# A change to a kernel

A Trainium2 kernel in Tile. Each change is traced through the code before it is run; then its result is given, and at the end why.

## The inputs

From the reference program:

~~~python
kernel_name = 'mk_gnn_ffn_d1_gnn_r8_1ae234'
~~~

The reference program's inputs, by name, type and shape:

~~~text
x: float32 [6250, 512]
src: int32 [100000]
dst: int32 [100000]
edge_attr_8: float32 [100000, 8]
L0_gnn_Wq: float32 [512, 512]
L0_gnn_bq: float32 [512]
L0_gnn_Wk: float32 [512, 512]
L0_gnn_bk: float32 [512]
L0_gnn_Wv: float32 [512, 512]
L0_gnn_bv: float32 [512]
L0_gnn_Wo: float32 [512, 512]
L0_gnn_bo: float32 [512]
L0_ffn_Wa: float32 [3, 160, 160]
L0_ffn_ba: float32 [3, 160]
L0_ffn_Ws: float32 [3, 160, 160]
L0_ffn_bs: float32 [3, 160]
~~~

## The kernel

This version passes the check below. Parts that the changes do not touch are left out, as marked.

~~~python
import math
from contextlib import ExitStack
import concourse.bass as bass
import concourse.tile as tile
from concourse import mybir
from concourse.ap import dram_disjoint_views
from concourse._compat import with_exitstack
F32 = mybir.dt.float32
I32 = mybir.dt.int32
AF = mybir.ActivationFunctionType
OP = mybir.AluOpType
AX = mybir.AxisListType
ET = mybir.EngineType
PSUM = bass.MemoryType.PSUM
DRAM = bass.MemoryType.DRAM
P = 128
# ... lines 17 to 19 left out
LOB = 17
OFF = 2048
LOM = (1 << LOB) - 1
ROW = 9
GB = 4
TK = 256
LA = 6
CAP = [34] + [25, 24, 23, 22, 21, 21, 20, 20, 20, 19, 19, 19] + [18] * 5 + [17] * 4 + [16] * 5 \
    + [15] * 5 + [14] * 4 + [13] * 4 + [12] * 3 + [11] * 3 + [10, 9, 8]
PART = 12
CG = 16
# ... lines 31 to 34 left out
):
    nc = tc.nc
    N, D = x.shape
    E = src.shape[0]
    H = edge_attr.shape[1]
    DK = D // H
    KC = D // P
    GE = Wa.shape[1]
    assert D == 512 and H == 8 and GE == 160
    NB = -(-N // P)
    NP = NB * P
    CE = -(-E // P)
    REM = E - (P - 1) * CE
    LO = 1024
# ... lines 49 to 52 left out
    LASTR = N - (NB - 1) * P
    const = ctx.enter_context(tc.tile_pool(name="const", bufs=1))
    dram = ctx.enter_context(tc.tile_pool(name="dram", bufs=1, space=DRAM))
    def ctile(shape, name, dt=F32, pool=const):
        return pool.tile(shape, dt, tag=name, name=name)
    iota_i = ctile([P, P], "iota_i", I32)
    nc.gpsimd.iota(iota_i, pattern=[[1, P]], base=0, channel_multiplier=0)
    part_i = ctile([P, 1], "part_i", I32)
    nc.gpsimd.iota(part_i, pattern=[[0, 1]], base=0, channel_multiplier=1)
    iota = ctile([P, P], "iota")
    nc.vector.tensor_copy(iota, iota_i)
    part = ctile([P, 1], "part")
    nc.vector.tensor_copy(part, part_i)
    ident = ctile([P, P], "ident")
    nc.vector.tensor_scalar(ident, iota, part, None, op0=OP.is_equal)
# ... lines 68 to 70 left out
    xx_d = ctile([NP, 2 * D], "xx_d", pool=dram)
# ... lines 72 to 77 left out
    nid = ctile([P, NB], "nid", I32)
# ... lines 79 to 81 left out
    def gather(dst_t, table, idx):
        nc.gpsimd.indirect_dma_start(
            out=dst_t, out_offset=None, in_=table,
            in_offset=bass.IndirectOffsetOnAxis(ap=idx, axis=0))
# ... lines 86 to 108 left out
    nc.gpsimd.iota(wgt_i, pattern=[[0, 4], [-1, 16]], base=16, channel_multiplier=0)
# ... lines 110 to 121 left out
    def sort_all(bufs, nh, nl, sgn, alt, psum, tick):
# ... lines 123 to 136 left out
        for d in range(1, nh.bit_length()):
            for j0 in range(0, nj, 4):
                j1 = min(j0 + 4, nj)
                pt = psum.tile([P, 4 * P], F32, tag="st", name="st")
# ... lines 141 to 143 left out
                nc.vector.tensor_tensor(
                    hv[1 - cur][:, j0 * nh:j1 * nh].rearrange("p (j h) -> p j h", h=nh),
                    pt[:, :(j1 - j0) * nh].rearrange("p (j h) -> p j h", h=nh),
                    sgn[:, d - 1, None, :nh].to_broadcast([P, j1 - j0, nh]), op=OP.mult)
# ... lines 148 to 153 left out
            for j0 in range(0, nj, 4):
                j1 = min(j0 + 4, nj)
                pt = psum.tile([P, 4 * P], F32, tag="st", name="st")
                for j in range(j0, j1):
                    nc.tensor.transpose(pt[:nh, (j - j0) * P:(j - j0 + 1) * P],
                                        hv[cur][:, j * nh:(j + 1) * nh], ident)
                nc.vector.tensor_copy(lv[1 - cur][:, j0 * P:j1 * P], pt[:nh, :(j1 - j0) * P])
# ... lines 161 to 165 left out
                tick()
        return lv[cur]
    with tc.tile_pool(name="sort", bufs=1, side="right") as sp, \
            tc.tile_pool(name="node", bufs=1, side="right") as wp, \
# ... lines 170 to 192 stand in the diff
        alt = ctile([P, 1], "alt", pool=sp)
        nc.vector.tensor_scalar(alt, alt_i, -2.0, 1.0, op0=OP.mult, op1=OP.add)
        gray = ctile([P, P], "gray", I32, pool=sp)
        nc.vector.tensor_scalar(gray, iota_i, 1, None, op0=OP.logical_shift_right)
        nc.vector.tensor_tensor(gray, gray, iota_i, op=OP.bitwise_xor)
        sgn = ctile([P, 7, P], "sgn", pool=sp)
        bit = ctile([P, 7, P], "bit", I32, pool=sp)
# ... lines 200 to 202 left out
        nc.vector.tensor_scalar(sgn, bit, -2.0, 1.0, op0=OP.mult, op1=OP.add)
        SG = 7
        NG = -(-NB // SG)
        xts = {}
        mean, rstd, shft = [ctile([P, NG * SG], nm, pool=wp) for nm in ("mean", "rstd", "shft")]
        if NB * P > N:
            nc.gpsimd.memset(rstd, 1.0)
            nc.gpsimd.memset(mean, 0.0)
        def nrows(b):
            return min(P, N - b * P)
        def load_x(b):
            xts[b] = np2.tile([P, D], F32, tag="xt", name="xt", bufs=3 * SG)
            nc.sync.dma_start(xts[b][:nrows(b)], x[b * P:b * P + nrows(b)])
        for b in range(SG):
            load_x(b)
# ... lines 218 to 234 stand in the diff
            g0, g1 = g * SG, min(g * SG + SG, NB)
            nc.scalar.activation(rstd[:, g0:g1], rstd[:, g0:g1], AF.Sqrt, bias=eps, scale=1.0 / D)
        def group_rstd(g):
            g0, g1 = g * SG, min(g * SG + SG, NB)
            nc.vector.reciprocal(rstd[:, g0:g1], rstd[:, g0:g1])
            nc.vector.tensor_tensor(shft[:, g0:g1], mean[:, g0:g1], rstd[:, g0:g1], op=OP.mult)
# ... lines 241 to 247 stand in the diff
        def turn(b, xn):
            r = nrows(b)
            pt = nps.tile([P, KC, P], F32, tag="tr", name="tr")
            for c in range(KC):
                nc.tensor.transpose(pt[:, c, :r], xn[:r, c * P:(c + 1) * P], ident[:r, :r])
            xnT = np2.tile([P, KC, P], F32, tag="xnT", name="xnT", bufs=3)
            nc.scalar.copy(xnT[:, :, :r], pt[:, :, :r])
            return xnT
        def node_work():
            xn, xnT = {}, {}
            group_rstd(0)
            for b in range(3):
                xn[b] = norm(b)
            xnT[0] = turn(0, xn.pop(0))
            yield
            seen = SG
            loaded = 2 * SG
            for b in range(NB):
                r = nrows(b)
# ... lines 267 to 273 stand in the diff
                        nc.tensor.matmul(pm[:r], xnT[b][:, c, :r], wkv[nm_][:, c, :],
                                         start=(c == 0), stop=(i == 1 and c == KC - 1))
                        if c < KC - 1 or i == 0:
                            yield
                    if i == 0:
                        nc.tensor.matmul(pm[:r], row1[:, :r], bkr, start=False, stop=True)
                        yield
                    nc.scalar.copy(kvt[:r, i * D:(i + 1) * D], pm[:r])
                nc.sync.dma_start(kv_d[b * P:b * P + r], kvt[:r])
                del xnT[b]
                if b + 3 < NB:
                    xn[b + 3] = norm(b + 3)
                for _ in range(3 if seen < b + 2 * SG else 1):
                    if seen < NB:
                        stats(seen)
                        if seen % SG == SG - 1 or seen == NB - 1:
                            group_sd(seen // SG)
# ... lines 291 to 293 left out
                            loaded += 1
                if b == 3:
                    group_rstd(1)
                elif (b + 6) % SG == 0 and 2 <= (b + 6) // SG < NG:
# ... lines 298 to 310 stand in the diff
                nc.gpsimd.memset(dt_, 0)
            nc.sync.dma_start(bt[:P - 1, :c1 - c0], full[:, c0:c1])
            nc.sync.dma_start(dt_[:P - 1, :c1 - c0], dfull[:, c0:c1])
            if last:
                r0 = (P - 1) * CE + c0
                nc.sync.dma_start(bt[P - 1:, :last], edge_attr[r0:r0 + last].rearrange(
                    "(p c) h -> p c h", p=1))
                nc.sync.dma_start(dt_[P - 1:, :last], dst[r0:r0 + last].rearrange(
# ... lines 319 to 325 stand in the diff
        def other_work():
            zr = ctile([P, 2 * D], "zr", pool=wp)
            nc.gpsimd.memset(zr, 0.0)
            if N < NP:
                nc.sync.dma_start(xx_d[N:], zr[:NP - N])
            nc.sync.dma_start(rec_d[0:1, :], zr[0:1, :ROW])
            yield
            chunks = list(range(0, CE, CB))
            cur = load_edges(chunks[0])
            for i in range(6):
# ... lines 336 to 354 stand in the diff
            nc.sync.dma_start(bvt, on_all(bv, 0, D))
            nc.sync.dma_start(bqr, bq.rearrange("(o n) -> o n", o=1))
            nc.sync.dma_start(bor, bo.rearrange("(o n) -> o n", o=1))
            wns = [load_step(s, w) for s, w in enumerate((Wa, Ws))]
            for s, (w, b_) in enumerate(((Wa, ba), (Ws, bs))):
                for p_ in range(2):
                    c = 2 * s + p_
                    cl = slice(c * R2, (c + 1) * R2)
                    with nc.allow_non_contiguous_dma(reason="a few columns of small matrices"):
                        for f0, col in ((0, 0), (2, 35)):
                            fr = slice(4 * p_ + f0, 4 * p_ + f0 + 2)
# ... lines 366 to 371 left out
                        nc.sync.dma_start(w2[cl, NC4, 2 * c:2 * c + 2], wc[P:])
                        for l, bt in ((0, b0), (1, b1)):
                            bc = b_[l].rearrange("(p n) -> p n", n=1)
                            nc.sync.dma_start(bt[:, c:c + 1], bc[:P])
# ... lines 376 to 382 stand in the diff
                for ic, (i0, ni) in enumerate(((0, P), (P, R2))):
                    nc.tensor.transpose(pt[ic][:ni, :P], wn[:, 0, i0:i0 + ni], ident)
                    nc.tensor.transpose(pt[ic][:ni, P:GE], wn[:R2, 1, i0:i0 + ni], ident[:R2, :R2])
                nc.scalar.copy(w1mm[s], pt[0][:, :P])
                for p_ in range(2):
                    c = 2 * s + p_
                    cl = slice(c * R2, (c + 1) * R2)
                    nc.scalar.copy(w1ml[c][:, cl], pt[0][:, P:GE])
                    nc.scalar.copy(w1lm[c][cl, :], pt[1][:R2, :P])
                    nc.scalar.copy(w1ll[cl, cl], pt[1][:R2, P:GE])
                yield
        for b in range(SG):
            stats(b)
        group_sd(0)
        nodes, others = node_work(), other_work()
        count = [0]
        def tick(units=1.2, other=True):
            count[0] += 1
            if count[0] > 12:
                a, b = int((count[0] - 1) * units), int(count[0] * units)
                for _ in range(b - a):
                    next(nodes, None)
            if other and count[0] % 3 == 0:
# ... lines 406 to 411 stand in the diff
        nc.vector.tensor_copy(F0, F0i)
        dg = ctile([P, P], "dg", pool=sp)
        nc.vector.tensor_scalar(dg, ident, F0, None, op0=OP.mult)
        ones = ctile([P, P], "ones", pool=sp)
        nc.gpsimd.memset(ones, 1.0)
        pF = sps.tile([P, 4 * P], F32, tag="st", name="pF")
        nc.tensor.matmul(pF[:, :P], ones, dg, start=True, stop=True)
        Fr = ctile([P, P], "Fr", pool=sp)
        nc.vector.tensor_copy(Fr, pF[:, :P])
        nn_i = ctile([P, NB], "nn_i", I32, pool=sp)
        nc.gpsimd.iota(nn_i, pattern=[[P, NB]], base=OFF, channel_multiplier=1)
        nn = ctile([P, NB], "nn", pool=sp)
        nc.vector.tensor_copy(nn, nn_i)
        skey = ctile([P, NB], "skey", I32, pool=sp)
        nc.vector.tensor_scalar(skey, nn_i, LOB, None, op0=OP.logical_shift_left)
# ... lines 427 to 433 stand in the diff
        nc.vector.tensor_scalar(rowf, rowf, -1.0, 0.0, op0=OP.add, op1=OP.max)
        row_i = ctile([P, NB], "row_i", I32, pool=sp)
        nc.vector.tensor_copy(row_i, rowf)
# ... lines 437 to 443 stand in the diff
            tick(1.3)
        Pn = ctile([P, 64], "Pn", pool=sp)
        nc.gpsimd.memset(Pn, float(E + NP))
        nc.vector.scalar_tensor_tensor(Pn[:, :NB], rowf, float(LO), cnt, op0=OP.mult, op1=OP.add)
        pP = sps.tile([P, 4 * P], F32, tag="st", name="pP")
        nc.tensor.transpose(pP[:64, :P], Pn, ident)
        nc.tensor.transpose(pP[:NB, P:P + 1], Pn[0:1, 1:NB + 1], ident[0:1, 0:1])
        PT = ctile([64, P + 1], "PT", pool=sp)
        nc.vector.tensor_copy(PT[:, :P], pP[:64, :P])
        nc.vector.tensor_copy(PT[:NB, P:], pP[:NB, P:P + 1])
        dgT = ctile([64, P], "dgT", pool=sp)
        nc.vector.tensor_tensor(dgT[:NB], PT[:NB, 1:], PT[:NB, :P], op=OP.subtract)
        nc.vector.tensor_scalar(dgT[:NB], dgT[:NB], -1.0, None, op0=OP.add)
        dgT_i = ctile([64, P], "dgT_i", I32, pool=sp)
        nc.vector.tensor_copy(dgT_i[:NB], dgT[:NB])
        nc.sync.dma_start(deg_d.rearrange("(b p) -> b p", p=P), dgT_i[:NB])
        k2 = [ctile([P, P], f"k2{i}", pool=sp) for i in range(2)]
        nc.vector.memset(k2[0], float(64 * (LOM + 1)))
        nc.vector.tensor_scalar(dgT[:NB], dgT[:NB], 63.0, -1.0, op0=OP.min, op1=OP.mult)
        nc.vector.tensor_scalar(dgT[:NB], dgT[:NB], 63.0, float(LOM + 1), op0=OP.add, op1=OP.mult)
        nc.vector.tensor_tensor(k2[0][:NB], dgT[:NB], PT[:NB, :P], op=OP.add)
        srt2 = sort_all(k2, 64, P, sgn, alt, sps, lambda: tick(0.3))
        pT = sps.tile([P, 4 * P], F32, tag="st", name="pT")
        nc.tensor.transpose(pT[:, :64], srt2, ident[:64, :64])
        pk_i = ctile([P, 64], "pk_i", I32, pool=sp)
# ... lines 469 to 471 left out
        cap = ctile([1, NB], "cap", pool=sp)
        for c in sorted(set(CAP)):
            bl = [b for b in range(NB) if CAP[b] == c]
            nc.gpsimd.memset(cap[:, bl[0]:bl[-1] + 1], float(c))
        dm_i = ctile([1, NB], "dm_i", I32, pool=sp)
        nc.vector.tensor_scalar(dm_i, pk_i[0:1, :NB], LOB, None, op0=OP.logical_shift_right)
        dm = ctile([1, NB], "dm", pool=sp)
        nc.vector.tensor_scalar(dm, dm_i, -1.0, 63.0, op0=OP.mult, op1=OP.add)
        ov = ctile([1, 1], "ov", pool=sp)
# ... lines 481 to 492 stand in the diff
        kgi = kg.bitcast(I32)
        fl = ap_.tile([P, first + C], I32, tag="fl" + t, name="fl", bufs=min(nbuf, 2))
        nc.vector.tensor_scalar(fl, kgi, LOB, None, op0=OP.logical_shift_right)
        if ids is not None:
            nc.vector.tensor_copy(f0, fl[:, 0:1])
            nc.vector.tensor_scalar(ids, fl[:, 0:1], float(-OFF), None, op0=OP.add)
        neg = ap_.tile([P, C], F32, tag="neg" + t, name="neg", bufs=nbuf)
        nc.vector.tensor_scalar(neg, fl[:, first:], f0, NEG, op0=OP.not_equal, op1=OP.mult)
        eid = ap_.tile([P, C], I32, tag="eid" + t, name="eid", bufs=nbuf)
        nc.vector.tensor_scalar(eid, kgi[:, first:], LOM, None, op0=OP.bitwise_and)
        return neg, eid
    def softmax(lg, rec, neg, m0, den0):
        n = lg.shape[1]
        nc.vector.scalar_tensor_tensor(lg, lg, SCALE, rec[:, :, 1:], op0=OP.mult, op1=OP.add)
        nc.vector.tensor_tensor(lg, lg, neg[:, :, None].to_broadcast([P, n, H]), op=OP.add)
        m = ap_.tile([P, H], F32, tag="m", name="m", bufs=3)
        nc.vector.tensor_reduce(m, lg.rearrange("p c h -> p h c"), AX.X, OP.max)
        if m0 is None:
# ... lines 511 to 513 left out
        nc.vector.tensor_tensor(lg, lg, m[:, None, :].to_broadcast([P, n, H]), op=OP.subtract)
        nc.scalar.activation(lg, lg, AF.Exp)
        den = ap_.tile([P, H], F32, tag="den", name="den", bufs=3)
        nc.vector.tensor_reduce(den, lg.rearrange("p c h -> p h c"), AX.X, OP.add)
        cor = None
        if m0 is not None:
            cor = ap_.tile([P, H], F32, tag="cor", name="cor")
            nc.vector.tensor_tensor(cor, m0, m, op=OP.subtract)
            nc.scalar.activation(cor, cor, AF.Exp)
            nc.vector.tensor_tensor(den0, den0, cor, op=OP.mult)
            nc.vector.tensor_tensor(den, den, den0, op=OP.add)
        return m, den, cor
    def heads(t):
        return t.rearrange("p (h d) -> p h d", h=H)
    def add_to(y, p_y, cor):
        nc.vector.tensor_tensor(y, y, cor[:, :, None].to_broadcast([P, H, DK]), op=OP.mult)
        nc.vector.tensor_tensor(y, y, heads(p_y), op=OP.add)
    def divide(y, sums, den):
        some = ap_.tile([P, 1], F32, tag="some", name="some")
        nc.vector.tensor_scalar(some, den[:, 0:1], 0.5, None, op0=OP.is_gt)
        nc.vector.tensor_scalar(den, den, 0.5, None, op0=OP.max)
        nc.vector.reciprocal(den, den)
        nc.vector.tensor_tensor(
            y, sums, den[:, :, None].to_broadcast([P, H, DK]), op=OP.mult)
        nc.vector.scalar_tensor_tensor(y, heads(bvt), some, y, op0=OP.mult, op1=OP.add)
    def scatter(dst_t, src_t, idx, rows):
# ... lines 540 to 558 stand in the diff
        nc.vector.tensor_reduce(
            dot[:, s:s + n, :], k.rearrange("p s (h d) -> p s h d", h=H), AX.X, OP.add)
    def weigh(kvt, n, p, s, on_act):
        v = kvt[:, :n, D:].rearrange("p s (h d) -> p s h d", h=H)
        if on_act:
            for i in range(n):
                for h in range(H):
                    nc.scalar.mul(v[:, i, h], v[:, i, h], p[:, s + i, h:h + 1])
# ... lines 567 to 590 stand in the diff
                                       op0=OP.mult, op1=OP.mult)
        s1 = o2.tile([P, GB], F32, tag="s1", name="s1", bufs=2)
        nc.vector.tensor_scalar(s1[:, :n], sd[:, :n], 1.0, None, op0=OP.add)
        xn = o2.tile([P, GB, P], F32, tag="xn", name="xn")
# ... lines 595 to 603 stand in the diff
            op0=OP.is_gt, op1=OP.mult)
        nm = o2.tile([P, GB, 4], F32, tag="nm", name="nm")
        nc.vector.tensor_reduce(
            nm[:, :n], sc[:, :n].rearrange("p j (q k) -> p j q k", q=4), AX.X, OP.max)
        nz = o2.tile([P, GB, 4], F32, tag="nz", name="nz")
        nc.vector.tensor_scalar(nz[:, :n], nm[:, :n], 0.0, None, op0=OP.is_gt)
        nc.vector.tensor_scalar(nm[:, :n], nm[:, :n], -1.0, 16.0, op0=OP.mult, op1=OP.add)
        ft = o2.tile([P, GB, 2, 4], F32, tag="ft", name="ft")
        nc.vector.tensor_tensor(
            ft[:, :n, :, 0:2], nm[:, :n].rearrange("p j (f a) -> p j a f", f=2),
# ... lines 614 to 626 stand in the diff
            h1 = o2.tile([P, NC4 + 1, TK], F32, tag="h1", name="h1")
            for c in range(NC4 + 1):
                pm = ops.tile([P, D], F32, tag="mm", name="pm3")
                nc.tensor.matmul(pm[:, :nt], w0[:, c * P:(c + 1) * P], fT[:, t0:t1],
# ... lines 631 to 636 stand in the diff
                    terms = [(w1mm[c // 2], c), (w1lm[c], NC4)]
                else:
                    terms = [(w1ml[k], k) for k in range(NC4)] + [(w1ll, NC4)]
                pm = ops.tile([P, D], F32, tag="mm", name="pm4")
                for i, (w, k) in enumerate(terms):
                    nc.tensor.matmul(pm[:, :nt], w, h1[:, k, :nt],
# ... lines 643 to 657 stand in the diff
        nc.vector.tensor_tensor(
            md[:, :n], fl[:, :n, 1:3], fl[:, :n, 0:1].to_broadcast([P, n, 2]), op=OP.mult)
        na = o2.tile([P, GB], F32, tag="na", name="na")
        nc.vector.tensor_scalar(na[:, :n], fl[:, :n, 1], -1.0, 1.0, op0=OP.mult, op1=OP.add)
        nc.vector.tensor_tensor(md[:, :n, 1], md[:, :n, 1], na[:, :n], op=OP.mult)
        ac = o2.tile([P, GB], F32, tag="ac", name="ac")
        nc.vector.tensor_tensor(ac[:, :n], md[:, :n, 0], md[:, :n, 1], op=OP.add)
        ys = o2.tile([P, GB, 2, 4], F32, tag="ys", name="ys")
        nc.vector.tensor_tensor(
            ys[:, :n].rearrange("p j s k -> p j (s k)"),
            py[:, :n].rearrange("p j s k -> p j (s k)"),
            b2.rearrange("p c k -> p (c k)")[:, None, :].to_broadcast([P, n, 8]), op=OP.add)
        nc.vector.tensor_tensor(
            ys[:, :n], ys[:, :n], md[:, :n, :, None].to_broadcast([P, n, 2, 4]), op=OP.mult)
        yr = o2.tile([P, GB, 2, 2], F32, tag="yr", name="yr")
        nc.vector.tensor_tensor(
            yr[:, :n].rearrange("p j a k -> p j (a k)"), ys[:, :n, 0], ys[:, :n, 1], op=OP.add)
        de = o2.tile([P, GB, 33], F32, tag="de", name="de")
        nc.vector.scalar_tensor_tensor(
            de[:, :n, 32], yr[:, :n, 1, 1], 0.5, ac[:, :n], op0=OP.is_gt, op1=OP.mult)
        dg = o2.tile([P, GB, 2], F32, tag="dg", name="dg")
        nc.vector.tensor_scalar(
            dg[:, :n], yr[:, :n, :, 0], 0.0, 15.0, op0=OP.max, op1=OP.min)
        nc.vector.tensor_scalar(dg[:, :n], dg[:, :n], 8388608.0, None, op0=OP.add)
        nc.vector.tensor_scalar(dg[:, :n], dg[:, :n], -8388608.0, None, op0=OP.add)
        d16 = de[:, :n, :32].rearrange("p j (a k) -> p j a k", a=2)
        nc.vector.tensor_tensor(
            d16, iota[:, None, None, :16].to_broadcast([P, n, 2, 16]),
            dg[:, :n, :, None].to_broadcast([P, n, 2, 16]), op=OP.is_equal)
        nc.vector.scalar_tensor_tensor(
            de[:, :n, :32], de[:, :n, :32], 2.0, ac[:, :n, None].to_broadcast([P, n, 32]),
            op0=OP.mult, op1=OP.mult)
        nc.vector.tensor_tensor(
            x1[:, :n, 128:161], x1[:, :n, 128:161], de[:, :n], op=OP.add)
    views = dram_disjoint_views(out, NB)
    st = {}
    def fetch_keys(b):
        C = CAP[b]
# ... lines 696 to 739 stand in the diff
                dot = ap_.tile([P, n_, H], F32, tag="dot", name="dot", bufs=2)
                kvs = []
                for s in range(s0, s1, 2):
                    n = min(2, s1 - s)
                    kvt = kvp.tile([P, 2, 2 * D], F32, tag="kv", name="kv")
                    for k in range(n):
                        gather(kvt[:, k, :], kv_d, rec[:, s + k, 0:1].bitcast(I32))
# ... lines 747 to 787 stand in the diff
    def general(b, rows):
        pc = o2.tile([P, 1], I32, tag="g_pc", name="pc")
        with nc.allow_non_contiguous_dma(reason="a column of a small table"):
            nc.sync.dma_start(pc, pos_d.rearrange("(b p) -> p b", p=P)[:, b])
        k0 = o2.tile([P, 1], F32, tag="g_k0", name="k0")
        gather(k0, words, pc)
        f_i = o2.tile([P, 1], I32, tag="g_f", name="f_i")
        nc.vector.tensor_scalar(f_i, k0.bitcast(I32), LOB, None, op0=OP.logical_shift_right)
        f0 = o2.tile([P, 1], F32, tag="g_f0", name="f0")
        nc.vector.tensor_copy(f0, f_i)
        ids = o2.tile([P, 1], I32, tag="g_id", name="ids")
        nc.vector.tensor_scalar(ids, f_i, float(-OFF), None, op0=OP.add)
        dg_i = o2.tile([P, 1], I32, tag="g_dg", name="dg_i")
        gather(dg_i, deg_d.rearrange("(m n) -> m n", n=1), ids)
# ... lines 802 to 804 left out
        nc.tensor.transpose(pt[0:1, :P], dg_f, ident)
        nr = o2.tile([1, 1], F32, tag="g_nr", name="nr")
        nc.vector.tensor_reduce(nr, pt[0:1, :P], AX.X, OP.max)
# ... lines 808 to 816 stand in the diff
        nc.vector.memset(m, FLOOR)
        den = o2.tile([P, H], F32, tag="g_d", name="den")
        nc.vector.memset(den, 0.0)
        rounds = nc.values_load(
            nr_i[0:1, 0:1], min_val=1, max_val=-(-E // CG),
            skip_runtime_bounds_check_because="no node has more edges than there are")
        with tc.For_i(0, rounds, 1):
            nc.vector.tensor_scalar(pc, pc, 1.0, float(NK - CG), op0=OP.add, op1=OP.min)
            kg = ap_.tile([P, CG], F32, tag="kg", name="kgg", bufs=2)
            gather(kg, words, pc)
            nc.vector.tensor_scalar(pc, pc, float(CG - 1), None, op0=OP.add)
            neg, eid = decode(kg, 0, CG, f0, "", LA + 2)
            rec = ap_.tile([P, CG, ROW], F32, tag="rec", name="recg", bufs=LA + 2)
            for s in range(CG):
                gather(rec[:, s, :], rec_d, eid[:, s:s + 1])
            dot = ap_.tile([P, CG, H], F32, tag="dot", name="dotg", bufs=2)
            kvs = []
            for s in range(0, CG, 2):
                kvt = kvp.tile([P, 2, 2 * D], F32, tag="kv", name="kvg")
                for i in range(2):
                    gather(kvt[:, i, :], kv_d, rec[:, s + i, 0:1].bitcast(I32))
                kvs.append((kvt, 2, s))
                dots(kvt, 2, q, dot, s)
            mx, dx, cor = softmax(dot, rec, neg, m, den)
            nc.vector.tensor_copy(m, mx)
            nc.vector.tensor_copy(den, dx)
            p_y = ops.tile([P, D], F32, tag="p_y", name="p_yg")
            for kvt, n, s in kvs:
                weigh(kvt, n, dot, s, False)
                for j in range(n):
                    nc.tensor.matmul(p_y, ident, kvt[:, j, D:], start=(s + j == 0),
                                     stop=(s + j == CG - 1))
# ... lines 849 to 857 stand in the diff
        general(slice(NB - 1, NB), LASTR)
_INS = ['x', 'src', 'dst', 'edge_attr_8', 'L0_gnn_Wq', 'L0_gnn_bq', 'L0_gnn_Wk', 'L0_gnn_bk', 'L0_gnn_Wv',
        'L0_gnn_bv', 'L0_gnn_Wo', 'L0_gnn_bo', 'L0_ffn_Wa', 'L0_ffn_ba', 'L0_ffn_Ws', 'L0_ffn_bs']
def kernel(**inputs):
# ... lines 862 to 868 left out
    for name in _INS:
        a = _np.ascontiguousarray(inputs[name])
        arrays[f"in_{name}_dram"] = a
        args.append(nc.dram_tensor(f"in_{name}_dram", a.shape, _mybir.dt.from_np(a.dtype), kind="ExternalInput").ap())
    shape = inputs["x"].shape
    args.append(nc.dram_tensor("out_0_dram", shape, _mybir.dt.float32, kind="ExternalOutput").ap())
# ... lines 875 to 878 left out
~~~

## The check

Each version is built for the chip and then run in the instruction-level simulator with its race detector on. The run must end, and the outputs must be finite and agree with the reference within bounds. A version can fail by a data race, a semaphore race, a deadlock, NaN or inf, wrong values, a read of memory that it has not written, or a refusal by the build. The simulator fills memory that was never written with NaN and refuses most reads of bytes that still belong to an earlier tile. Tile gives a tile its slot at its first write; tiles of one tag take their slots in the order in which the code first writes them, while other ready work may be reordered; a deadlock over slots is found when the kernel is built.

## Change 1, to the kernel above

~~~diff
--- before.py
+++ after.py
@@ -170,23 +170,29 @@
             tc.tile_pool(name="node2", bufs=2, side="right") as np2, \
             tc.tile_pool(name="sps", bufs=2, space=PSUM) as sps, \
             tc.tile_pool(name="nps", bufs=2, space=PSUM) as nps, \
-            tc.manual_schedule(engines={ET.PE, ET.Activation, ET.DVE, ET.Pool}):
+            ExitStack() as ctx2, \
+            tc.manual_schedule(engines={ET.PE, ET.Activation, ET.DVE, ET.Pool, ET.SP}):
         key = [ctile([P, LO], f"key{i}", pool=sp) for i in range(2)]
         ki = key[0].bitcast(I32)
         src_i = ctile([P, LO], "src_i", I32, pool=sp)
         nc.sync.dma_start(src_i[:P - 1, :CE], src[:(P - 1) * CE].rearrange("(p c) -> p c", c=CE))
-        nc.sync.dma_start(src_i[P - 1:, :REM], src[(P - 1) * CE:].rearrange("(p c) -> p c", p=1))
-        if REM < CE:
-            pad = ctile([1, CE - REM], "pad", I32, pool=sp)
-            nc.gpsimd.memset(pad, NP)
-            nc.scalar.dma_start(src_i[P - 1:, REM:CE], pad)
+        nc.sync.dma_start(src_i[P - 1:, :CE], src[E - CE:].rearrange("(p c) -> p c", p=1))
         nc.gpsimd.iota(src_i[:, CE:CE + NB], pattern=[[P, NB]], base=0, channel_multiplier=1)
         nc.gpsimd.memset(src_i[:, CE + NB:], NP)
         num_i = ctile([P, CE], "num_i", I32, pool=sp)
         nc.gpsimd.iota(num_i, pattern=[[1, CE]], base=1, channel_multiplier=CE)
-        nc.vector.tensor_scalar(src_i, src_i, float(OFF), None, op0=OP.add)
-        nc.vector.tensor_scalar(ki[:, CE:], src_i[:, CE:], LOB, None, op0=OP.logical_shift_left)
-        nc.vector.tensor_scalar(ki[:, :CE], src_i[:, :CE], LOB, None, op0=OP.logical_shift_left)
+        col_i = ctile([P, CE], "col_i", I32, pool=sp)
+        nc.gpsimd.iota(col_i, pattern=[[1, CE]], base=0, channel_multiplier=0)
+        twice = ctile([P, 1], "twice", pool=sp)
+        nc.vector.tensor_scalar(twice, part, float(P - 1), float(CE - REM), op0=OP.is_equal,
+                                op1=OP.mult)
+        nc.vector.tensor_scalar(num_i, num_i, twice, None, op0=OP.subtract)
+        nc.vector.tensor_scalar(col_i, col_i, twice, float(NP + OFF), op0=OP.is_lt, op1=OP.mult)
+        nc.vector.tensor_scalar(ki[:, CE:], src_i[:, CE:], float(OFF), None, op0=OP.add)
+        nc.vector.tensor_scalar(ki[:, CE:], ki[:, CE:], LOB, None, op0=OP.logical_shift_left)
+        nc.vector.scalar_tensor_tensor(ki[:, :CE], src_i[:, :CE], float(OFF), col_i,
+                                       op0=OP.add, op1=OP.max)
+        nc.vector.tensor_scalar(ki[:, :CE], ki[:, :CE], LOB, None, op0=OP.logical_shift_left)
         nc.vector.tensor_tensor(ki[:, :CE], ki[:, :CE], num_i, op=OP.bitwise_or)
         alt_i = ctile([P, 1], "alt_i", I32, pool=sp)
         nc.vector.tensor_scalar(alt_i, part_i, 1, None, op0=OP.bitwise_and)
@@ -218,17 +224,17 @@
         wkv = {}
         for nm, w in (("k", Wk), ("v", Wv)):
             wkv[nm] = ctile([P, KC, D], "w" + nm, pool=wp)
-            nc.scalar.dma_start(wkv[nm], w.rearrange("(c p) n -> p c n", p=P))
+            nc.sync.dma_start(wkv[nm], w.rearrange("(c p) n -> p c n", p=P))
         bkr = ctile([1, D], "bkr", pool=wp)
-        nc.scalar.dma_start(bkr, bk.rearrange("(o n) -> o n", o=1))
+        nc.sync.dma_start(bkr, bk.rearrange("(o n) -> o n", o=1))
         for b in range(SG, 2 * SG):
             load_x(b)
         def stats(b):
             r = nrows(b)
-            jk = np2.tile([P, D], F32, tag="jk", name="jk", bufs=2)
+            jk = np2.tile([P, D], F32, tag="jk", name="jk", bufs=1)
             nc.scalar.activation(jk[:r], xts[b][:r], AF.Copy, scale=-1.0 / D,
                                  accum_out=mean[:r, b:b + 1])
-            jk = np2.tile([P, D], F32, tag="jk", name="jk", bufs=2)
+            jk = np2.tile([P, D], F32, tag="jk", name="jk", bufs=1)
             nc.scalar.activation(jk[:r], xts[b][:r], AF.Square, bias=mean[:r, b:b + 1], scale=1.0,
                                  accum_out=rstd[:r, b:b + 1])
         def group_sd(g):
@@ -241,7 +247,9 @@
         def norm(b):
             r = nrows(b)
             xn = np2.tile([P, D], F32, tag="xn", name="xn", bufs=4)
-            nc.scalar.activation(xn[:r], xts.pop(b)[:r], AF.Identity, bias=shft[:r, b:b + 1],
+            xt = xts.pop(b)
+            nc.sync.dma_start(xx_d[b * P:b * P + r, :D], xt[:r])
+            nc.scalar.activation(xn[:r], xt[:r], AF.Identity, bias=shft[:r, b:b + 1],
                                  scale=rstd[:r, b:b + 1])
             nc.sync.dma_start(xx_d[b * P:b * P + r, D:], xn[:r])
             return xn
@@ -267,7 +275,7 @@
                 if b + 1 < NB:
                     xnT[b + 1] = turn(b + 1, xn.pop(b + 1))
                     yield
-                kvt = np2.tile([P, 2 * D], F32, tag="kvt", name="kvt", bufs=4)
+                kvt = np2.tile([P, 2 * D], F32, tag="kvt", name="kvt", bufs=3)
                 for i, nm_ in enumerate("kv"):
                     pm = nps.tile([P, D], F32, tag="mm", name="pm", bufs=4)
                     for c in range(KC):
@@ -298,13 +306,15 @@
                     group_rstd((b + 6) // SG)
                 yield
         CB = 196
+        eg_cm = tc.tile_pool(name="edge", bufs=2, side="right")
+        eg = eg_cm.__enter__()
         full = edge_attr[:(P - 1) * CE].rearrange("(p c) h -> p c h", c=CE)
         rec_v = rec_d[1:].rearrange("(p c) k -> p c k", p=P)
         dfull = dst[:(P - 1) * CE].rearrange("(p c) -> p c", c=CE)
         def load_edges(c0):
             c1 = min(c0 + CB, CE)
-            bt = np2.tile([P, CB, H], F32, tag="bt", name="bt")
-            dt_ = np2.tile([P, CB], I32, tag="dt", name="dt")
+            bt = eg.tile([P, CB, H], F32, tag="bt", name="bt")
+            dt_ = eg.tile([P, CB], I32, tag="dt", name="dt")
             last = max(min(c1, REM) - c0, 0)
             if last < c1 - c0:
                 nc.gpsimd.memset(bt, 0.0)
@@ -319,7 +329,7 @@
                     "(p c) -> p c", p=1))
             return bt, dt_, c0, c1
         def load_step(s, w):
-            wn = np2.tile([P, 2, GE], F32, tag="wn", name="wn")
+            wn = eg.tile([P, 2, GE], F32, tag="wn", name="wn")
             nc.sync.dma_start(wn[:, 0, :], w[1, :P, :])
             nc.sync.dma_start(wn[:R2, 1, :], w[1, P:, :])
             return wn
@@ -336,19 +346,14 @@
                 yield
             for i in range(len(chunks)):
                 nxt = load_edges(chunks[i + 1]) if i + 1 < len(chunks) else None
-                for _ in range(4):
+                for _ in range(6):
                     yield
                 bt, dt_, c0, c1 = cur
-                R = np2.tile([P, CB, ROW], F32, tag="R", name="R", bufs=1)
+                R = eg.tile([P, CB, ROW], F32, tag="R", name="R")
                 nc.scalar.copy(R[:, :c1 - c0, 1:], bt[:, :c1 - c0])
                 nc.gpsimd.tensor_copy(R.bitcast(I32)[:, :c1 - c0, 0], dt_[:, :c1 - c0])
                 nc.sync.dma_start(rec_v[:, c0:c1], R[:, :c1 - c0])
                 cur = nxt
-                yield
-            for r0 in range(0, N, 8 * P):
-                r1 = min(r0 + 8 * P, N)
-                nc.sync.dma_start(xx_d[r0:r1, :D], x[r0:r1])
-                yield
                 yield
             nc.sync.dma_start(wq, Wq.rearrange("(c p) n -> p c n", p=P))
             nc.sync.dma_start(wo, Wo.rearrange("(c p) n -> p c n", p=P))
@@ -376,7 +381,7 @@
                             nc.sync.dma_start(bt[cl, NC4:], bc[P:])
                         nc.sync.dma_start(b2[:, c, :], on_all(b_, 2 * GE + 100, 2))
                     yield
-            for _ in range(4):
+            for _ in range(6):
                 yield
             for s, wn in enumerate(wns):
                 pt = [nps.tile([P, D], F32, tag="tr", name="ptw") for _ in range(2)]
@@ -406,6 +411,10 @@
                 next(others, None)
         srt = sort_all(key, P, LO, sgn, alt, sps, tick)
         nc.sync.dma_start(sorted_d.rearrange("(p c) -> p c", c=LO), srt)
+        for _ in others:
+            pass
+        eg_cm.__exit__(None, None, None)
+        gp = ctx2.enter_context(tc.tile_pool(name="gr", bufs=7, side="right"))
         F0i = ctile([P, 1], "F0i", I32, pool=sp)
         nc.vector.tensor_scalar(F0i, srt.bitcast(I32)[:, 0:1], LOB, None, op0=OP.logical_shift_right)
         F0 = ctile([P, 1], "F0", pool=sp)
@@ -427,7 +436,7 @@
         rowf = ctile([P, NB], "rowf", pool=sp)
         for c0 in range(0, NB, SG):
             n = min(SG, NB - c0)
-            cmp = np2.tile([P, SG, P], F32, tag="gr", name="cmp", bufs=5)
+            cmp = gp.tile([P, SG, P], F32, tag="gr", name="cmp")
             nc.vector.tensor_tensor(cmp[:, :n], Fr[:, None, :].to_broadcast([P, n, P]),
                                     nn[:, c0:c0 + n, None].to_broadcast([P, n, P]), op=OP.is_lt)
             nc.vector.tensor_reduce(rowf[:, c0:c0 + n], cmp[:, :n], AX.X, OP.add)
@@ -437,7 +446,7 @@
         cnt = ctile([P, NB], "cnt", pool=sp)
         srows = sorted_d.rearrange("(p c) -> p c", c=LO)
         for b in range(NB):
-            gr = np2.tile([P, LO], F32, tag="gr", name="gr", bufs=5)
+            gr = gp.tile([P, LO], F32, tag="gr", name="gr")
             gather(gr, srows, row_i[:, b:b + 1])
             nc.vector.tensor_scalar(gr, gr, skey.bitcast(F32)[:, b:b + 1], None, op0=OP.is_lt,
                                     op1=OP.add, accum_out=cnt[:, b:b + 1])
@@ -481,12 +490,11 @@
         nc.vector.tensor_tensor(dm, dm, cap, op=OP.is_gt)
         nc.vector.tensor_reduce(ov, dm, AX.X, OP.max)
         nc.vector.tensor_copy(over_i, ov)
-        for it in (nodes, others):
-            for _ in it:
-                pass
+        for _ in nodes:
+            pass
     main = dict(reuse_waits="tile")
     ap_ = ctx.enter_context(tc.tile_pool(name="ap", bufs=2, **main))
-    kvp = ctx.enter_context(tc.tile_pool(name="kvp", bufs=12, **main))
+    kvp = ctx.enter_context(tc.tile_pool(name="kvp", bufs=11, **main))
     o2 = ctx.enter_context(tc.tile_pool(name="o2", bufs=1, **main))
     ops = ctx.enter_context(tc.tile_pool(name="ops", bufs=2, space=PSUM, **main))
     def decode(kg, first, C, f0, t, nbuf, ids=None):
@@ -540,19 +548,18 @@
         nc.gpsimd.indirect_dma_start(
             out=dst_t, out_offset=bass.IndirectOffsetOnAxis(ap=idx[:rows], axis=0),
             in_=src_t[:rows], in_offset=None)
-    def project(xg):
+    def project(xg, q):
         pt = ops.tile([P, KC, P], F32, tag="tr", name="tr")
         for c in range(KC):
             nc.tensor.transpose(pt[:, c, :], xg[:, D + c * P:D + (c + 1) * P], ident)
         xT = o2.tile([P, KC, P], F32, tag="xT", name="xT", bufs=2)
         nc.scalar.copy(xT, pt)
+        yield
         pm = ops.tile([P, D], F32, tag="mm", name="pmq")
         for c in range(KC):
             nc.tensor.matmul(pm, xT[:, c, :], wq[:, c, :], start=(c == 0), stop=False)
         nc.tensor.matmul(pm, row1, bqr, start=False, stop=True)
-        q = o2.tile([P, D], F32, tag="q", name="q", bufs=2)
         nc.scalar.copy(q, pm)
-        return q
     def dots(kvt, n, q, dot, s):
         k = kvt[:, :n, :D]
         nc.vector.tensor_tensor(k, k, q[:, None, :].to_broadcast([P, n, D]), op=OP.mult)
@@ -567,24 +574,28 @@
         else:
             nc.vector.tensor_tensor(
                 v, v, p[:, s:s + n, :, None].to_broadcast([P, n, H, DK]), op=OP.mult)
-    def attend_out(y, x1, mv):
+    def attend_out(y, xg, x1, mv):
         pt = ops.tile([P, KC, P], F32, tag="tr", name="tr")
         yf = y.rearrange("p h d -> p (h d)")
         for c in range(KC):
             nc.tensor.transpose(pt[:, c, :], yf[:, c * P:(c + 1) * P], ident)
         yT = o2.tile([P, KC, P], F32, tag="xT", name="yT", bufs=2)
         nc.scalar.copy(yT, pt)
+        yield
         pm = ops.tile([P, D], F32, tag="mm", name="pm2")
         for c in range(KC):
             nc.tensor.matmul(pm, yT[:, c, :], wo[:, c, :], start=(c == 0), stop=False)
         nc.tensor.matmul(pm, row1, bor, start=False, stop=True)
-        nc.vector.tensor_tensor(x1, pm, x1, op=OP.add)
+        yield
+        yield
+        nc.vector.tensor_tensor(x1, pm, xg[:, :D], op=OP.add)
         st = o2.tile([P, 6], F32, tag="st", name="st", bufs=2)
         nc.vector.bn_stats(st, x1)
         nc.vector.bn_aggr(mv, st)
     def alu(x1, mv, n):
         sd = o2.tile([P, GB], F32, tag="sd", name="sd", bufs=2)
         nc.scalar.activation(sd[:, :n], mv[:, :n, 1], AF.Sqrt, bias=eps, scale=1.0)
+        yield
         nc.vector.reciprocal(sd[:, :n], sd[:, :n])
         nb_ = o2.tile([P, GB], F32, tag="nb", name="nb", bufs=2)
         nc.vector.scalar_tensor_tensor(nb_[:, :n], mv[:, :n, 0], -1.0, sd[:, :n],
@@ -595,9 +606,10 @@
         for j in range(n):
             nc.vector.tensor_scalar(
                 xn[:, j], x1[:, j, :P], mv[:, j, 0:1], sd[:, j:j + 1], op0=OP.subtract, op1=OP.mult)
-            nc.scalar.activation(x1[:, j, :D], x1[:, j, :D], AF.Identity, bias=nb_[:, j:j + 1],
+            nc.scalar.activation(x1[:, j], x1[:, j], AF.Identity, bias=nb_[:, j:j + 1],
                                  scale=s1[:, j:j + 1])
         ntok = n * P
+        yield
         sc = o2.tile([P, GB, 4 * 16], F32, tag="sc", name="sc")
         nc.vector.scalar_tensor_tensor(
             sc[:, :n], xn[:, :n, 16:80], 0.5, wgt[:, None, :].to_broadcast([P, n, 64]),
@@ -614,13 +626,16 @@
             nz[:, :n].rearrange("p j (f a) -> p j a f", f=2), op=OP.mult)
         nc.vector.tensor_copy(
             ft[:, :n, :, 2:4], xn[:, :n, None, 105:107].to_broadcast([P, n, 2, 2]))
+        yield
         pf = ops.tile([P, D], F32, tag="tr", name="pf")
         for j in range(n):
             nc.tensor.transpose(
                 pf[:8, j * P:(j + 1) * P], ft[:, j].rearrange("p a f -> p (a f)"), ident)
+        yield
         fT = o2.tile([8, GB * P], F32, tag="fT", name="fT")
         nc.vector.tensor_copy(fT[:, :ntok], pf[:8, :ntok])
         yf = o2.tile([8, GB * P], F32, tag="yf", name="yf")
+        yield
         for t0 in range(0, ntok, TK):
             t1 = min(t0 + TK, ntok)
             nt = t1 - t0
@@ -631,6 +646,7 @@
                                  start=True, stop=True)
                 nc.scalar.activation(h1[:, c, :nt], pm[:, :nt], AF.Relu,
                                      bias=b0[:, c:c + 1], scale=1.0)
+            yield
             h2 = o2.tile([P, NC4 + 1, TK], F32, tag="h2", name="h2")
             for c in range(NC4 + 1):
                 if c < NC4:
@@ -643,15 +659,20 @@
                                      start=(i == 0), stop=(i == len(terms) - 1))
                 nc.scalar.activation(h2[:, c, :nt], pm[:, :nt], AF.Relu,
                                      bias=b1[:, c:c + 1], scale=1.0)
+                if c % 2:
+                    yield
+            yield
             p3 = ops.tile([8, D], F32, tag="p3", name="p3", bufs=1)
             for c in range(NC4 + 1):
                 nc.tensor.matmul(p3[:, :nt], w2[:, c, :], h2[:, c, :nt],
                                  start=(c == 0), stop=(c == NC4))
+            yield
             nc.vector.tensor_copy(yf[:, t0:t1], p3[:, :nt])
         py = ops.tile([P, GB, 2, 4], F32, tag="py", name="py", bufs=1)
         for j in range(n):
             nc.tensor.transpose(py[:, j].rearrange("p s k -> p (s k)"),
                                 yf[:, j * P:(j + 1) * P], ident[:8, :8])
+        yield
         fl = o2.tile([P, GB, 3], F32, tag="fl2", name="fl")
         nc.vector.tensor_scalar(fl[:, :n], xn[:, :n, 0:3], 0.5, None, op0=OP.is_gt)
         md = o2.tile([P, GB, 2], F32, tag="md", name="md")
@@ -696,44 +717,95 @@
         t, nbuf = ("0", 1) if b == 0 else ("", LA + 2)
         kg = ap_.tile([P, C + 1], F32, tag="kg" + t, name="kg", bufs=min(nbuf, 2))
         gather(kg, words, pos_i[:, b:b + 1])
+        st[b] = dict(kg=kg)
+    def read_keys(b):
+        C = CAP[b]
+        t, nbuf = ("0", 1) if b == 0 else ("", LA + 2)
         f0 = ap_.tile([P, 1], F32, tag="f0", name="f0")
-        neg, eid = decode(kg, 1, C, f0, t, nbuf, ids=nid[:, b:b + 1])
+        neg, eid = decode(st[b]["kg"], 1, C, f0, t, nbuf, ids=nid[:, b:b + 1])
         rec = ap_.tile([P, C, ROW], F32, tag="rec" + t, name="rec", bufs=nbuf)
-        st[b] = dict(neg=neg, rec=rec, eid=eid, left=list(range(C)))
+        st[b].update(neg=neg, rec=rec, eid=eid, left=list(range(C)))
     def fetch_rec(b, n):
         s_ = st[b]
         for s in s_["left"][:n]:
             gather(s_["rec"][:, s, :], rec_d, s_["eid"][:, s:s + 1])
         s_["left"] = s_["left"][n:]
+    ends = {}
+    def fetch_nodes(b):
+        if b - 4 in ends:
+            run(ends.pop(b - 4))
+        xg = ap_.tile([P, 2 * D], F32, tag="xg", name="xg", bufs=4)
+        gather(xg, xx_d, nid[:, b:b + 1])
+        st[b].update(xg=xg, q=o2.tile([P, D], F32, tag="q", name="q", bufs=3))
+    going = []
+    alus = []
     groups = {}
-    def fetch_nodes(b):
+    def pump():
+        for g in list(going) + alus[:1]:
+            if next(g, True):
+                (going if g in going else alus).remove(g)
+    def run(g):
+        while alus and g in alus and g is not alus[0]:
+            run(alus[0])
+        for _ in g:
+            pass
+        for l in (going, alus):
+            if g in l:
+                l.remove(g)
+    def group_end(g, n):
+        x1, mv, _ = groups[g]
+        for _ in alu(x1, mv, n):
+            yield
+        yield
+        yield
+        for j in range(n):
+            scatter(views[g + j], x1[:, j], nid[:, g + j:g + j + 1],
+                    LASTR if g + j == NB - 1 else P)
+    def start_group(g):
+        if g - 2 * GB in groups:
+            run(groups.pop(g - 2 * GB)[2])
+        groups[g] = [o2.tile([P, GB, D], F32, tag="x1", name="x1", bufs=2),
+                     o2.tile([P, GB, 2], F32, tag="mv", name="mv", bufs=2), None]
+    def part_end(b, i, parts, p_y, cor, den):
+        for _ in range(3):
+            yield
+        s_ = st[b]
+        if i:
+            y = s_["y"]
+            add_to(y, p_y, cor)
+        else:
+            y = s_["y"] = o2.tile([P, H, DK], F32, tag="y", name="y", bufs=2)
+            if parts > 1:
+                nc.vector.tensor_copy(y, heads(p_y))
+        if i < parts - 1:
+            return
+        divide(y, y if i else heads(p_y), den)
+        yield
         g = b - b % GB
-        if g not in groups:
-            groups[g] = (o2.tile([P, GB, 2 * D], F32, tag="x1", name="x1", bufs=2),
-                         o2.tile([P, GB, 2], F32, tag="mv", name="mv", bufs=2))
-        gather(groups[g][0][:, b - g], xx_d, nid[:, b:b + 1])
-    later = []
-    with tc.manual_schedule(engines={ET.Pool}):
+        if g == b:
+            start_group(g)
+        x1, mv, _ = groups[g]
+        for _ in attend_out(y, s_["xg"], x1[:, b - g], mv[:, b - g]):
+            yield
+        del st[b]
+        if b - g == GB - 1 or b == NB - 1:
+            groups[g][2] = group_end(g, b - g + 1)
+            alus.append(groups[g][2])
+    with tc.manual_schedule(engines={ET.PE, ET.Activation, ET.DVE, ET.Pool}):
         for b in range(LA + 1):
             fetch_keys(b)
+            read_keys(b)
             if b:
                 fetch_rec(b - 1, P)
-        for b in range(2):
-            fetch_nodes(b)
+        fetch_nodes(0)
+        run(project(st[0]["xg"], st[0]["q"]))
         for b in range(NB):
             C = CAP[b]
             s_ = st[b]
-            rec = s_["rec"]
-            x1, mv = groups[b - b % GB]
-            j0 = b % GB
-            if b + LA + 1 < NB:
-                fetch_keys(b + LA + 1)
+            rec, q = s_["rec"], s_["q"]
             ahead = b + LA if b + LA < NB else None
-            while later and later[0][0] <= b:
-                later.pop(0)[1]()
-            q = project(x1[:, j0])
             parts = -(-C // PART)
-            m = den = y = None
+            m = den = None
             for i in range(parts):
                 s0, s1 = C * i // parts, C * (i + 1) // parts
                 n_ = s1 - s0
@@ -747,41 +819,33 @@
                     kvs.append((kvt, n, s - s0))
                     if ahead is not None:
                         fetch_rec(ahead, 2)
+                    if s == s0 and i == 0:
+                        if b + LA + 1 < NB:
+                            fetch_keys(b + LA + 1)
+                        if b + 1 < NB:
+                            fetch_nodes(b + 1)
+                    pump()
+                    if s == s0 and i == parts - 1 and b + 1 < NB:
+                        pj = project(st[b + 1]["xg"], st[b + 1]["q"])
+                        going.append(pj)
                     dots(kvt, n, q, dot, s - s0)
-                if i == parts - 1:
-                    if ahead is not None:
-                        fetch_rec(ahead, P)
-                    if b + 2 < NB:
-                        fetch_nodes(b + 2)
+                    if s == s0 + 2 and i == parts - 1 and b + LA + 1 < NB:
+                        read_keys(b + LA + 1)
+                if i == parts - 1 and ahead is not None:
+                    fetch_rec(ahead, P)
                 m, den, cor = softmax(dot, rec[:, s0:s1], s_["neg"][:, s0:s1], m, den)
                 p_y = ops.tile([P, D], F32, tag="p_y", name="p_y")
                 for k, (kvt, n, s) in enumerate(kvs):
-                    weigh(kvt, n, dot, s, (k * 3) % 5 >= 2)
+                    weigh(kvt, n, dot, s, k % 2 == 1)
                     for j in range(n):
                         nc.tensor.matmul(p_y, ident, kvt[:, j, D:], start=(s + j == 0),
                                          stop=(s + j == n_ - 1))
-                if i:
-                    add_to(y, p_y, cor)
-                    if i == parts - 1:
-                        divide(y, y, den)
-                else:
-                    y = o2.tile([P, H, DK], F32, tag="y", name="y", bufs=2)
-                    if parts == 1:
-                        divide(y, heads(p_y), den)
-                    else:
-                        nc.scalar.copy(y, heads(p_y))
-            attend_out(y, x1[:, j0, :D], mv[:, j0])
-            if j0 == GB - 1 or b == NB - 1:
-                alu(x1, mv, j0 + 1)
-                def store(x1=x1, b=b, j0=j0):
-                    for j in range(j0 + 1):
-                        blk = b - j0 + j
-                        scatter(views[blk], x1[:, j, :D], nid[:, blk:blk + 1],
-                                LASTR if blk == NB - 1 else P)
-                later.append((b + 3, store))
-            del st[b]
-        for _, f in later:
-            f()
+                ends[b] = part_end(b, i, parts, p_y, cor, den)
+                going.append(ends[b])
+            if b + 1 < NB:
+                run(pj)
+        while going or alus:
+            pump()
     with nc.allow_non_contiguous_dma(reason="columns of a small table"):
         over = nc.values_load(over_i[0:1, 0:1], min_val=0, max_val=1,
                               skip_runtime_bounds_check_because="it is the result of a comparison")
@@ -808,9 +872,10 @@
         nr_i = o2.tile([1, 1], I32, tag="g_ni", name="nr_i")
         nc.vector.tensor_scalar(nr_i, nr, 1.0, float(CG - 1), op0=OP.max, op1=OP.add)
         nc.vector.tensor_scalar(nr_i, nr_i, CG.bit_length() - 1, None, op0=OP.logical_shift_right)
-        x1 = o2.tile([P, GB, 2 * D], F32, tag="x1", name="x1", bufs=2)
-        gather(x1[:, 0], xx_d, ids)
-        q = project(x1[:, 0])
+        xg = ap_.tile([P, 2 * D], F32, tag="xg", name="xgg", bufs=4)
+        gather(xg, xx_d, ids)
+        q = o2.tile([P, D], F32, tag="q", name="qg", bufs=3)
+        run(project(xg, q))
         y = o2.tile([P, H, DK], F32, tag="y", name="y", bufs=2)
         nc.vector.memset(y, 0.0)
         m = o2.tile([P, H], F32, tag="g_m", name="m")
@@ -849,9 +914,10 @@
             add_to(y, p_y, cor)
         divide(y, y, den)
         mv = o2.tile([P, GB, 2], F32, tag="mv", name="mv", bufs=2)
-        attend_out(y, x1[:, 0, :D], mv[:, 0])
-        alu(x1, mv, 1)
-        scatter(out, x1[:, 0, :D], ids, rows)
+        x1 = o2.tile([P, GB, D], F32, tag="x1", name="x1", bufs=2)
+        run(attend_out(y, xg, x1[:, 0], mv[:, 0]))
+        run(alu(x1, mv, 1))
+        scatter(out, x1[:, 0], ids, rows)
     with tc.If(over > 0):
         with tc.For_i(0, NB - 1, 1) as b:
             general(bass.ds(b, 1), P)
~~~

### Trace

1. Hunks, in order.
 - Sort prologue: `src_i` loses `pad`; `col_i`, `twice` are new; `ki` is built differently; SP becomes a manually ordered engine.
 - The loads of `wkv` and `bkr` move from `nc.scalar` to `nc.sync`; `jk` goes to 1 buffer.
 - `norm` also stores `xt` to `xx_d[..., :D]`; `kvt` goes 4 to 3.
 - Edge tiles move to pool `eg`; `R` gets 2 buffers; the bulk `x` to `xx_d` copy goes.
 - `others` is drained after the sort, `eg` closes, `gp` opens with 7 `gr` slots.
 - `project`, `attend_out`, `alu` become generators; `x1` narrows to D; `xg`, `q` are allocated in `fetch_nodes`; `kvp` goes 12 to 11.
 - The main loop runs in manual order on PE, ACT, DVE and Pool, with `pump`, `run`, `part_end`, `group_end`.
 - `general` follows the new signatures.

2. Are the keys of the last partition right? It now loads `src[E - CE:]`, so column j holds edge E-CE+j. `num_i` there is 1 + j + 127*CE, minus `twice` = CE-REM. Since E = 127*CE+REM, this is E-CE+j+1, the one-based number wanted. Columns j < CE-REM repeat edges of partition 126; `col_i` there becomes NP+OFF, and `op1=OP.max` with src+OFF replaces the key with the pad node. Other partitions have `twice` = 0, so `col_i` is 0 and max leaves the key. If REM = CE, nothing is masked. The pad count stays CE-REM.

3. Types: values stay far below 2^24 before the shift, so fp32 arithmetic on int32 is exact (the Trainium skill's VectorE page states that limit). `ki[:, CE:]` and `ki[:, :CE]` cover all LO columns, and `src_i` is fully written by two DMAs, one iota and one memset. `twice` is a [P,1] fp32 pointer scalar beside an immediate, the form already used with `f0, NEG`.

4. Who writes `xx_d` now that the bulk copy is gone? `norm(b)` stores both halves for rows b*P to b*P+r, and it is called for 0..2 before the loop and for b+3 < NB inside, hence for all 49 blocks. Rows from N on come from `zr`. `for _ in nodes` finishes before the main gathers. Nothing is left unwritten.

5. Can ordered SP close a cycle over `xt`? The load counter starts at 14; its lines are partly left out, with `loaded += 1` visible. Assuming one load per stats turn, step 2 loads through block 22 with blocks through 5 normalised: 17 live. Step 3 loads through 25 with 6 normalised: 19. Step 4 onward holds 19, within 21. `kvt` is written by ACT and stored on SP in the same trip; no waiter depends on a later instruction.

6. Pools: `eg` holds 2*(6272+784+1280+7056) = 30784 bytes and `gp` 28672, in turn; the old tags held about 44 KiB, so space falls even with `col_i`. In the main phase `x1` drops 16384, `xg` adds 16384, `q` adds 2048, `kv` drops 8192: net smaller. Are edge tiles used after `eg_cm.__exit__`? `for _ in others` precedes it, so `wn`, `bt`, `R` have all their readers emitted.

7. Main loop, first trip: `fetch_nodes(0)` allocates `xg`, `q`; `run(project(...))` writes q. C=34 gives parts 11, 11, 12, six pumps each. At the first chunk `fetch_keys(7)` and `fetch_nodes(1)` run; in the last part `project` for block 1 starts after the first pump, and `read_keys(7)` runs at the second chunk. Does `q` precede its first reader? `run(pj)` at block end closes that.

8. Key tiles: during block b `neg` and `eid` live for b..b+7, eight against LA+2 = 8. `fetch_rec(b+6)` needs `read_keys(b+6)`, emitted in block b-1. `nid[:, b+1]` was written in `read_keys(b+1)`. All in order.

9. `part_end` calls: three yields; call 4 divides; 5 transposes; 6 multiplies; 7 idles; 8 reads `pm`. So `p_y` lives four pumps past its part. The shortest non-final part is C=13, part 0: 6 edges, three pumps. Then old `p_y` and new `p_y` coexist, two slots; after part 1's four pumps both have been read before the third is written. `den` has three slots; at most two are held there. `cor` and `y` fit in two each.

10. "mm" has two slots, one held by `attend_out` over calls 6 to 8. Can two attends hold at once? Consecutive ends are at least four pumps apart, so the next is at call 4 or less. The other slot serves `project` and `alu`, whose `pm3`/`pm4` are read by ACT at once. "tr": `pf` is held across a yield, while other users copy out before yielding. "xT" holds one for project and one for attend. These hold if a free slot is chosen rather than a fixed rotation; Tile takes slots from a free pool. `p3` and `py` have one slot each, and `alus[:1]` advances only one alu.

11. Can `pump` remove a generator twice? It snapshots `alus[:1]`; if `start_group` ran that generator meanwhile, `.remove(g)` would raise. `group_end` with four blocks needs 19 calls (alu 16 yields, two more, then the end). Tightest case: group 40 joins at block 45 pump 2 and steps from pump 3: 4 + 5 (C=10) + 5 (C=9) + 4 (C=8) = 18 calls, and the 19th is the first trailing pump. `start_group(48)` comes at call 5 of block 48's end, trailing pump 5. By then it has finished. Group 36 starts at block 41 pump 3 and ends at block 44 pump 3, before `start_group(44)` in block 45 pump 5.

12. Tail: block 47's end finishes at trailing pump 4, giving group 44; group 48 finishes later and queues behind it. `x1` then holds groups 44 and 48, two slots, with 40 scattered. `while going or alus` drains everything, the scatters included.

13. `xg` has four slots; `fetch_nodes(b+1)` first runs `ends.pop(b-3)`, so the oldest `xg` has had its residual read emitted. `kvp` 11 against six tiles per part: the excess gathers wait on matmuls already emitted. Every wait points backward in emission.

14. Legality: `divide` and `add_to` take one PSUM input; the residual add reads `pm` in PSUM and `xg` in SBUF; GpSimd touches no PSUM. `general` writes `xg`, q, `x1[:, 0]` before use, and `x1[:, j]` is exactly D wide.

15. Weighing: no fault is established. The riskiest new access is the `pm` held across yields under in-order PE, closed by the spacing of calls in step 10 and the free-slot choice; next is the one-pump-class margin of group 40, closed by the count in step 11. The left-out load lines leave a small doubt. The forecast is a pass.

Verdict before the run: it passes the check (chance of passing: 77 in 100).

### Result

The version passed the check. It also gave the right result on a Trainium2 chip.

## Why change 1 passed

A near version deadlocked:

~~~text
DeadlockException: Deadlock detected!
Tile xn_19066 (needed by I-19067, InstTensorScalarPtr from kernel.py::607) is waiting for a slot of tag 'xn' (without tag= or offset=, a tile's tag is its name) of pool 'o2' (bufs=1); all of that tag's slots are held by xn_19012.
Tile pm4_19088 (needed by I-19089, InstMatmult from kernel.py::658) is waiting for a slot of tag 'mm' of pool 'ops' (bufs=2); all of that tag's slots are held by pm4_19070, pm4_19074.
If the tiles on a line above must be live at the same time, raise bufs= for their tag or give some of them another tag.
  line 934, in kernel: with _tile.TileContext(nc) as tc:
~~~

From that version to this one (the hunks that bear on the fault; 3 others are left out):

~~~diff
--- before.py
+++ after.py
@@ -731,19 +731,26 @@
             gather(s_["rec"][:, s, :], rec_d, s_["eid"][:, s:s + 1])
         s_["left"] = s_["left"][n:]
+    ends = {}
     def fetch_nodes(b):
+        if b - 4 in ends:
+            run(ends.pop(b - 4))
         xg = ap_.tile([P, 2 * D], F32, tag="xg", name="xg", bufs=4)
         gather(xg, xx_d, nid[:, b:b + 1])
         st[b].update(xg=xg, q=o2.tile([P, D], F32, tag="q", name="q", bufs=3))
     going = []
+    alus = []
     groups = {}
     def pump():
-        for g in list(going):
+        for g in list(going) + alus[:1]:
             if next(g, True):
-                going.remove(g)
+                (going if g in going else alus).remove(g)
     def run(g):
+        while alus and g in alus and g is not alus[0]:
+            run(alus[0])
         for _ in g:
             pass
-        if g in going:
-            going.remove(g)
+        for l in (going, alus):
+            if g in l:
+                l.remove(g)
     def group_end(g, n):
         x1, mv, _ = groups[g]
@@ -784,5 +791,5 @@
         if b - g == GB - 1 or b == NB - 1:
             groups[g][2] = group_end(g, b - g + 1)
-            going.append(groups[g][2])
+            alus.append(groups[g][2])
     with tc.manual_schedule(engines={ET.PE, ET.Activation, ET.DVE, ET.Pool}):
         for b in range(LA + 1):
@@ -835,8 +841,9 @@
                         nc.tensor.matmul(p_y, ident, kvt[:, j, D:], start=(s + j == 0),
                                          stop=(s + j == n_ - 1))
-                going.append(part_end(b, i, parts, p_y, cor, den))
+                ends[b] = part_end(b, i, parts, p_y, cor, den)
+                going.append(ends[b])
             if b + 1 < NB:
                 run(pj)
-        while going:
+        while going or alus:
             pump()
     with nc.allow_non_contiguous_dma(reason="columns of a small table"):
~~~

`alu` is a generator whose `xn` tile (tag "xn", one slot) lives from its second call until late reads such as `xn[:, :n, 0:3]`. Two of them stepped alternately on in-order engines can block each other. The tail gives that chance: block 47's end joins group 44 at trailing pump 4, and block 48's joins group 48 at trailing pump 8, while group 44 needs 19 calls.

Here `alus.append(groups[g][2])` and `list(going) + alus[:1]` step only the oldest, and `run` drains `alus[0]` first, so group 48 starts after group 44 has ended.

The near version put both in `going`. Its message says `xn_19066` waits for the slot held by `xn_19012`, and `pm4_19088` for slots held by `pm4_19070` and `pm4_19074`. The pump count puts `xn_19066` in group 48 and the other four tiles in group 44, whose first `pm4` tiles come one pump after that `xn` write. The second `xn` write blocks DVE; ACT then likely stops at the Identity write of `x1`, which must follow that DVE read. ACT therefore never empties the older group's `pm4` tiles, and the older group cannot reach its last `xn` read. The slot rule comes from the message; the order comes from the code's `manual_schedule`.

The trace in hindsight. The forecast was right. Step 12 came closest: group 48 "queues behind it". Step 10 used "`alus[:1]` advances only one alu" only for `p3` and `py`; no step named the single `xn` slot, and step 15 ranked `pm` as the riskiest access.

Step 15 is false in "one-pump-class margin of group 40": by step 11's own numbers that group ends at trailing pump 1 and `start_group(48)` comes at trailing pump 5, four pumps later. Step 8 is false for `eid`: the last reader of block b's `eid` is a gather of `fetch_rec(ahead, 2)`, emitted in block b-6 (for blocks 0 to 5, of `fetch_rec(b - 1, P)` ahead of the loop), so during block b only those of b+6 and b+7 are live; the count of eight holds for `neg`, and the slots suffice either way.

Step 5 rested on a left-out load line; step 10 on Tile taking slots from a free pool, which the printed code does not show. Step 13's "Every wait points backward" was asserted, not counted. The pass settles that the build finds no slot cycle and that the checked outputs agree; the chip run gave the right result too.

To carry over. When helpers become generators stepped alternately under a manual engine order, check whether two instances of one generator can be live together, the short tail group included, and compare that with the slots of every tile held across a yield.
